# A change to a kernel

A Trainium2 kernel in Tile for eight cores. Each change is traced through the code before it is run; then its result is given, and at the end why.

## The inputs

From the reference program:

~~~python
kernel_name = 'mk_seq_postln_d1_jaxref_r8_846206'
~~~

The reference program's inputs, by name, type and shape, before any split over the cores:

~~~text
L0_attn_X: bfloat16 [2, 1024, 256]
L0_attn_ln_g: bfloat16 [256]
L0_attn_ln_b: bfloat16 [256]
L0_attn_Wq: bfloat16 [256, 256]
L0_attn_bq: bfloat16 [256]
L0_attn_Wk: bfloat16 [256, 256]
L0_attn_bk: bfloat16 [256]
L0_attn_Wv: bfloat16 [256, 256]
L0_attn_bv: bfloat16 [256]
L0_attn_Wo: bfloat16 [256, 256]
L0_attn_bo: bfloat16 [256]
L0_ffn_U: bfloat16 [8, 256, 64]
L0_ffn_V: bfloat16 [8, 64, 256]
L0_ffn_W1: bfloat16 [256, 256]
L0_ffn_b1: bfloat16 [256]
L0_ffn_W2: bfloat16 [256, 8]
L0_ffn_b2: bfloat16 [8]
~~~

## The kernel

This version passes the check below.

~~~python
import concourse.bass as bass
import concourse.tile as tile
from concourse import mybir
F32 = mybir.dt.float32
BF16 = mybir.dt.bfloat16
I32 = mybir.dt.int32
ALU = mybir.AluOpType
ACTF = mybir.ActivationFunctionType
AX = mybir.AxisListType
SHIFT = 33.0
FB_ENGINES = (mybir.EngineType.PE, mybir.EngineType.DVE, mybir.EngineType.Activation, mybir.EngineType.Pool, mybir.EngineType.SP)
NEG = -1.0e30
SUM_MIN, SUM_MAX = 1.0e-32, 1.0e36
ALL_OK = 0x45000000
def input_shard_spec():
    return {"L0_attn_X": ("core_a", None, None)}
def kernel(tc, ins, outs):
    nc = tc.nc
    X = ins["L0_attn_X"]
    out = outs[0]
    with tc.sbuf_pool(name="cst", bufs=1) as cst, tc.sbuf_pool(name="wk", bufs=2) as wk, \
            tc.sbuf_pool(name="pp", bufs=6) as pp, \
            tc.psum_pool(name="ps_s", bufs=2) as ps_s, tc.psum_pool(name="ps_m", bufs=2) as ps_m, \
            tc.psum_pool(name="ps_a", bufs=2) as ps_a, \
            tc.manual_schedule(engines={mybir.EngineType.PE, mybir.EngineType.Pool, mybir.EngineType.DVE, mybir.EngineType.Activation}):
        def T(shape, dt, name):
            return cst.tile(shape, dt, name=name)
        x2 = X[0, :, :]
        xT = [T([128, 2, 512], BF16, "xT%d" % n) for n in range(2)]
        xr = [T([128, 4, 256], BF16, "xr%d" % n) for n in range(2)]
        xo = T([128, 2, 1, 256], BF16, "xo")
        wq = T([128, 2, 256], BF16, "wq")
        wkk = T([128, 2, 256], BF16, "wkk")
        wv = T([128, 2, 256], BF16, "wv")
        wo = T([128, 2, 256], BF16, "wo")
        w1 = T([128, 2, 256], BF16, "w1")
        w2 = T([128, 2, 8], BF16, "w2")
        u_sb = T([128, 2, 8, 64], BF16, "u_sb")
        vT = T([128, 2, 512], BF16, "vT")
        g = T([128, 2], BF16, "g")
        b = T([128, 2], BF16, "b")
        bq = T([128, 2], BF16, "bq")
        bv = T([128, 2], BF16, "bv")
        b1 = T([128, 2], BF16, "b1")
        bo = T([1, 256], BF16, "bo")
        b2 = T([1, 8], BF16, "b2")
        def wap(n):
            return ins[n].rearrange("(t p) e -> p t e", p=128)
        def vap(n):
            return ins[n].rearrange("(t p) -> p t", p=128)
        def xr_load(n):
            nc.scalar.dma_start(out=xr[n][:], in_=x2[512 * n:512 * (n + 1), :].rearrange("(t p) d -> p t d", p=128))
        nc.gpsimd.dma_start(out=g[:], in_=vap("L0_attn_ln_g"))
        xr_load(0)
        nc.sync.dma_start(out=wkk[:], in_=wap("L0_attn_Wk"))
        nc.sync.dma_start_transpose(out=xT[0][:], in_=x2[0:512, :])
        nc.scalar.dma_start(out=wq[:], in_=wap("L0_attn_Wq"))
        nc.scalar.dma_start(out=wv[:], in_=wap("L0_attn_Wv"))
        nc.scalar.preload_act_table_set("natural_log_exp_and_others")
        onesb = T([128, 128], BF16, "onesb")
        ident = T([128, 128], BF16, "ident")
        cen = T([128, 2, 128], BF16, "cen")
        negt = T([128, 132], BF16, "negt")
        Lw = T([128, 132], BF16, "Lw")
        L = T([128, 128], BF16, "L")
        W01 = T([128, 132], BF16, "W01")
        M01 = T([128, 32], BF16, "M01")
        pidx = T([128, 1], I32, "pidx")
        m_eo = T([128, 2], F32, "m_eo")
        eps = T([128, 1], F32, "eps")
        vp = T([128, 8, 8, 48], BF16, "vp")
        gf = T([128, 2], F32, "gf")
        gd = T([128, 2], BF16, "gd")
        gq = T([128, 2, 256], BF16, "gq")
        gv = T([128, 2, 256], BF16, "gv")
        nc.vector.memset(onesb[:], 1.0)
        nc.vector.memset(cen[:, 1, :], -1.0 / 256)
        nc.vector.memset(eps[:], 1e-5)
        nc.gpsimd.iota(pidx[:], pattern=[[0, 1]], base=0, channel_multiplier=1)
        nc.gpsimd.affine_select(out=ident[:], in_=onesb[:], pattern=[[-1, 128]], compare_op=ALU.is_equal,
                                fill=0.0, base=0, channel_multiplier=1)
        nc.gpsimd.dma_start(out=b[:], in_=vap("L0_attn_ln_b"))
        nc.gpsimd.dma_start(out=bq[:], in_=vap("L0_attn_bq"))
        nc.gpsimd.tensor_scalar(out=cen[:, 0, :], in0=ident[:], scalar1=-1.0 / 256, scalar2=None, op0=ALU.add)
        nc.gpsimd.memset(negt[:], NEG)
        for r in range(4):
            nc.gpsimd.affine_select(out=Lw[32 * r:32 * r + 32, :], in_=negt[32 * r:32 * r + 32, :], pattern=[[1, 132]],
                                    compare_op=ALU.is_gt, fill=0.0, base=-3, channel_multiplier=-4)
        nc.gpsimd.memset(vp[:, 0:4, :, 16:32], 1.0)
        nc.gpsimd.dma_start(out=bv[:], in_=vap("L0_attn_bv"))
        nc.gpsimd.dma_start(out=b1[:], in_=vap("L0_ffn_b1"))
        nc.gpsimd.memset(vp[:, 4:8, :, 16:32], 1.0)
        nc.gpsimd.memset(W01[:], 1.0)
        nc.gpsimd.affine_select(out=W01[:], in_=W01[:], pattern=[[1, 132]], compare_op=ALU.is_ge, fill=0.0, base=0, channel_multiplier=-1)
        nc.gpsimd.dma_start(out=bo[:], in_=ins["L0_attn_bo"][:].unsqueeze(0))
        nc.gpsimd.dma_start(out=w2[:], in_=wap("L0_ffn_W2"))
        nc.gpsimd.dma_start(out=b2[:], in_=ins["L0_ffn_b2"][:].unsqueeze(0))
        Mw = T([128, 516], F32, "Mw")
        nc.gpsimd.memset(Mw[:], NEG)
        nc.gpsimd.affine_select(out=Mw[:], in_=Mw[:], pattern=[[1, 516]], compare_op=ALU.is_gt, fill=0.0, base=-3, channel_multiplier=-4)
        b1f = T([128, 2], F32, "b1f")
        nc.gpsimd.tensor_copy(out=b1f[:], in_=b1[:])
        xr_load(1)
        nc.sync.dma_start_transpose(out=xT[1][:], in_=x2[512:1024, :])
        nc.sync.dma_start(out=wo[:], in_=wap("L0_attn_Wo"))
        pid_sp = nc.sync.partition_id()
        c_sp = pid_sp % 4
        nc.sync.dma_start(
            out=xo[:],
            in_=x2.rearrange("(h p c) d -> p h c d", h=2, c=4)[:, :, bass.ds(c_sp, 1), :],
        )
        for t in range(2):
            nc.sync.dma_start(out=u_sb[:, t, :, :], in_=ins["L0_ffn_U"].rearrange("k (t p) r -> t p k r", p=128)[t])
        nc.sync.dma_start(out=w1[:], in_=wap("L0_ffn_W1"))
        nc.sync.dma_start_transpose(out=vT[:], in_=ins["L0_ffn_V"].rearrange("k r d -> (k r) d"))
        st = T([128, 8, 6], F32, "st")
        mv = T([128, 8, 2], F32, "mv")
        rk = T([128, 8], F32, "rk")
        rhi = T([128, 8], BF16, "rhi")
        rlo = T([128, 8], BF16, "rlo")
        lnv = T([128, 8], F32, "lnv")
        def stats_dve(ts):
            for t in ts:
                nc.vector.bn_stats(out=st[:, t, :], in_=xr[t // 4][:, t % 4, :])
        def aggr_dve(ts):
            for t in ts:
                nc.vector.bn_aggr(out=mv[:, t, :], in_=st[:, t, :])
        def stats_act(n):
            s = slice(4 * n, 4 * n + 4)
            nc.scalar.activation(out=lnv[:, s], in_=mv[:, s, 1], func=ACTF.Ln, bias=eps[:, 0:1])
            nc.scalar.activation(out=rk[:, s], in_=lnv[:, s], func=ACTF.Exp, scale=-0.5)
        def split(n):
            s = slice(4 * n, 4 * n + 4)
            nc.vector.tensor_copy(out=rhi[:, s], in_=rk[:, s])
            nc.vector.tensor_tensor(out=rlo[:, s], in0=rk[:, s], in1=rhi[:, s], op=ALU.subtract)
        def stile():
            return ps_s.tile([128, 2, 512], F32, name="s")
        def mtile(shape, dt=F32):
            return ps_m.tile(shape, dt, name="m")
        def atile():
            return ps_a.tile([128, 512], F32, name="acc")
        ck = T([128, 2, 256], BF16, "ck")
        cq = T([128, 2, 256], BF16, "cq")
        cv = T([128, 2, 256], BF16, "cv")
        kT = T([128, 2, 1024], BF16, "kT")
        qm = T([128, 2, 2, 256], BF16, "qm")
        cqv = T([128, 2], F32, "cqv")
        pbv = T([128, 2], F32, "pbv")
        cvb = T([128, 2], BF16, "cvb")
        def rB(n, p):
            for i in range(2):
                for t in range(4):
                    nc.tensor.matmul(p[:, 128 * t:128 * (t + 1)],
                                     lhsT=(rhi, rlo)[i][:, 4 * n + t:4 * n + t + 1].broadcast_to([128, 128]), rhs=ident[:],
                                     start=i == 0 and t == 0, stop=i == 1, skip_group_check=True)
        def kmm(n, T_, dst):
            for kt in range(2):
                nc.tensor.matmul(dst, lhsT=ck[:, kt, 128 * T_:128 * (T_ + 1)], rhs=xT[n][:, kt, :], start=kt == 0, stop=kt == 1)
        def qmm(h, T_, dst):
            for kt in range(2):
                nc.tensor.matmul(dst, lhsT=cq[:, kt, 128 * T_:128 * (T_ + 1)],
                                 rhs=xT[h][:, kt, :].rearrange("p (i c) -> p c i", c=4)[:, bass.ds(c_pe, 1), :],
                                 start=kt == 0, stop=kt == 1)
        def vmm(t, dst):
            for kt in range(2):
                nc.tensor.matmul(dst, lhsT=xT[t // 4][:, kt, 128 * (t % 4):128 * (t % 4 + 1)], rhs=cv[:, kt, :],
                                 start=kt == 0, stop=kt == 1)
        def vevac(t, src, eng):
            dst = vp[:, t, :, :].rearrange("p a (e x) -> p a e x", x=16)[:, :, 0:3:2, :]
            src = src.rearrange("p (a e d) -> p a e d", e=2, d=16)
            if eng is nc.scalar:
                nc.scalar.mul(out=dst, in_=src, mul=rk[:, t:t + 1])
            else:
                eng.tensor_scalar(out=dst, in0=src, scalar1=rk[:, t:t + 1], scalar2=None, op0=ALU.mult)
        def qevac(h, T_, q, rbs):
            qt = wk.tile([128, 1, 128], F32, name="qt")
            rown = rbs.rearrange("p (i c) -> p c i", c=4)[:, bass.ds(c_dve, 1), :]
            nc.vector.tensor_tensor(out=qt[:], in0=q, in1=rown, op=ALU.mult)
            for e in range(2):
                nc.vector.tensor_scalar(out=qm[:, T_, e, 128 * h:128 * (h + 1)], in0=qt[:, 0, :], scalar1=cqv[:, T_:T_ + 1],
                                        scalar2=m_eo[:, e:e + 1], op0=ALU.add, op1=ALU.mult)
        def dummy(dst, n, width=512):
            for _ in range(n):
                nc.tensor.matmul(dst[:, 0:width], lhsT=onesb[:], rhs=onesb[:, 0:1].broadcast_to([128, width]), start=True, stop=True)
        if True:
            sA, sB = stile(), stile()
            dummy(sA[:, 1, :], 10)
            pid_pe = nc.tensor.partition_id()
            c_pe = pid_pe % 4
            pid_dve = nc.vector.partition_id()
            c_dve = pid_dve % 4
            nc.vector.tensor_scalar(out=pidx[:], in0=pidx[:], scalar1=16, scalar2=None, op0=ALU.bitwise_and)
            nc.vector.tensor_scalar(out=m_eo[:, 0:1], in0=pidx[:], scalar1=0.0, scalar2=None, op0=ALU.is_equal)
            nc.vector.tensor_scalar(out=m_eo[:, 1:2], in0=pidx[:], scalar1=0.0, scalar2=None, op0=ALU.is_gt)
            nc.vector.tensor_copy(out=gf[:], in_=g[:])
            nc.vector.tensor_scalar(out=gd[:], in0=g[:], scalar1=1.0 / 256, scalar2=None, op0=ALU.mult)
            pc_k = atile()
            for kt in range(2):
                nc.tensor.matmul(pc_k[:, 0:256], lhsT=gd[:, kt:kt + 1].broadcast_to([128, 128]), rhs=wkk[:, kt, :],
                                 start=kt == 0, stop=kt == 1)
            dummy(sA[:, 1, :], 3)
            stats_dve(range(4))
            aggr_dve(range(4))
            def center(dst, src, ps):
                pc = ps.rearrange("p (m e) -> p m e", m=2)
                for mt in range(2):
                    for kt in range(2):
                        nc.tensor.matmul(pc[:, mt, :], lhsT=cen[:, 0 if mt == kt else 1, :], rhs=src[:, kt, :],
                                         start=kt == 0, stop=kt == 1)
                nc.scalar.copy(out=dst[:], in_=pc)
            for t in range(2):
                nc.scalar.mul(out=gq[:, t, :], in_=wq[:, t, :], mul=gf[:, t:t + 1])
            stats_act(0)
            for t in range(2):
                nc.vector.scalar_tensor_tensor(out=ck[:, t, :], in0=wkk[:, t, :], scalar=gf[:, t:t + 1], in1=pc_k[:, 0:256],
                                               op0=ALU.mult, op1=ALU.subtract)
            center(cq, gq, sA[:, 0, :])
            split(0)
            for t in range(2):
                nc.vector.tensor_scalar(out=gv[:, t, :], in0=wv[:, t, :], scalar1=gf[:, t:t + 1], scalar2=None, op0=ALU.mult)
            pb = mtile([128, 4])
            for i, w in enumerate((wq, wv)):
                for T_ in range(2):
                    for kt in range(2):
                        nc.tensor.matmul(pb[:, 2 * i + T_:2 * i + T_ + 1], lhsT=w[:, kt, 128 * T_:128 * (T_ + 1)], rhs=b[:, kt:kt + 1],
                                         start=kt == 0, stop=kt == 1)
            rb0, rbs0 = atile(), T([128, 512], F32, "rbs0")
            rB(0, rb0)
            nc.scalar.copy(out=rbs0[:], in_=rb0[:])
            kmm(0, 0, sB[:, 0, :])
            pq0 = atile()
            pq0v = pq0[:, 0:256].rearrange("p (t i) -> p t i", t=2)
            for T_ in range(2):
                qmm(0, T_, pq0v[:, T_:T_ + 1, :])
            pcv = mtile([128, 512])
            center(cv, gv, pcv[:])
            nc.vector.tensor_copy(out=L[:].unsqueeze(1), in_=Lw[:, bass.ds(3 - c_dve, 128)].unsqueeze(1))
            nc.vector.tensor_tensor(out=cqv[:], in0=pb[:, 0:2], in1=bq[:], op=ALU.add)
            nc.vector.tensor_copy(out=pbv[:], in_=pb[:, 2:4])
            stats_dve(range(4, 5))
            nc.vector.tensor_tensor(out=kT[:, 0, 0:512], in0=sB[:, 0, :], in1=rbs0[:], op=ALU.mult)
            qevac(0, 0, pq0v[:, 0:1, :], rbs0[:])
            kt1 = mtile([128, 512])
            kmm(0, 1, kt1[:])
            pv = {}
        def f_m01():
            nc.vector.tensor_copy(out=M01[:].unsqueeze(2),
                                  in_=W01[:, bass.ds(c_dve, 128)].rearrange("p (x c) -> p x c", c=4)[:, :, 0:1])
        def f_mask(k):
            def f():
                for o, w in ((0, 128), (224, 64)):
                    blk = P_t[k][:, :, o:o + 2 * w].rearrange("p r (s x) -> p r s x", s=2)[:, :, :, 0:32]
                    nc.gpsimd.tensor_tensor(out=blk, in0=blk, in1=M01[:].unsqueeze(1).unsqueeze(1).broadcast_to([128, 4, 2, 32]), op=ALU.mult)
            return f
        def f_kq1():
            nc.vector.tensor_tensor(out=kT[:, 1, 0:512], in0=kt1[:], in1=rbs0[:], op=ALU.mult)
            qevac(0, 1, pq0v[:, 1:2, :], rbs0[:])
        def f_vm(t):
            def f():
                if t % 2 == 0:
                    pv[t // 2] = mtile([128, 2, 256])
                vmm(t, pv[t // 2][:, t % 2, :])
            return f
        def f_ve(t):
            return lambda: vevac(t, pv[t // 2][:, t % 2, :], nc.vector)
        def f_st():
            stats_dve(range(5, 8))
            aggr_dve(range(4, 8))
        def f_act1():
            stats_act(1)
        def f_split():
            split(1)
        uT = T([128, 4, 256], BF16, "uT")
        rbs1 = T([128, 512], F32, "rbs1")
        pq1 = []
        def f_qmm1():
            pq1.append(mtile([128, 2, 128]))
            for T_ in range(2):
                qmm(1, T_, pq1[0][:, T_:T_ + 1, :])
        def f_rb1():
            nc.vector.tensor_tensor(out=cvb[:], in0=pbv[:], in1=bv[:], op=ALU.add)
            p = atile()
            rB(1, p)
            nc.vector.tensor_copy(out=rbs1[:], in_=p[:])
        def f_q1(T_):
            return lambda: qevac(1, T_, pq1[0][:, T_:T_ + 1, :], rbs1[:])
        xob = T([128, 2, 256], BF16, "xob")
        def f_cbo():
            p = mtile([128, 512])
            for T_ in range(2):
                nc.tensor.matmul(p[:, 0:256], lhsT=cvb[:, T_:T_ + 1].broadcast_to([128, 128]), rhs=wo[:, T_, :], start=T_ == 0, stop=False)
            nc.tensor.matmul(p[:, 0:256], lhsT=onesb[0:1, :], rhs=bo[:], start=False, stop=True)
            nc.vector.tensor_tensor(out=xob[:], in0=xo[:, :, 0, :], in1=p[:, 0:256].unsqueeze(1).broadcast_to([128, 2, 256]), op=ALU.add)
        def f_k1(T_):
            def f():
                pk = mtile([128, 512])
                kmm(1, T_, pk[:])
                nc.vector.tensor_tensor(out=kT[:, T_, 512:1024], in0=pk[:], in1=rbs1[:], op=ALU.mult)
            return f
        def f_v1(tt):
            def f():
                pv = mtile([128, 2, 256])
                for j in range(2):
                    vmm(2 * tt + j, pv[:, j, :])
                for j in range(2):
                    vevac(2 * tt + j, pv[:, j, :], nc.vector)
            return f
        def f_u(jj):
            def f():
                pu = mtile([128, 2, 256], BF16)
                for j in range(2):
                    for dt in range(2):
                        nc.tensor.transpose(pu[:, j, 128 * dt:128 * (dt + 1)],
                                            u_sb[:, dt, 4 * jj + 2 * j:4 * jj + 2 * j + 2, :].rearrange("p k r -> p (k r)"), ident[:])
                nc.vector.tensor_copy(out=uT[:, 2 * jj:2 * jj + 2, :], in_=pu[:])
            return f
        yo = [T([128, 256], BF16, "y0"), T([128, 256], BF16, "y1")]
        avs = [T([128, 2, 128], BF16, "av%d" % h) for h in range(2)]
        recs = [T([128, 2, 2, 4], F32, "rec%d" % h) for h in range(2)]
        pairs = []
        order = [(0, T_, e, 0) for T_ in range(2) for e in range(2)]
        order += [(1, T_, e, c) for c in range(2) for T_ in range(2) for e in range(2)]
        for h, T_, e, c in order:
            segs, off = [], 0
            for t in range(4 * c, 4 * c + 4):
                c0 = 32 * (t - 4 * h) if t // 4 == h else 0
                segs.append((t, c0, 128 - c0, off))
                off += 128 - c0
            pairs.append((h, T_, e, segs, off, e == 0 and c == 0, e == 1 and c == h))
        S_t, P_t, acc_t = {}, {}, {}
        PE_MASK = {11}
        def dum(n, width=256):
            def f():
                if (0, 0) not in acc_t:
                    acc_t[0, 0] = atile()
                for _ in range(n):
                    nc.tensor.matmul(acc_t[0, 0][:, 256:256 + width], lhsT=onesb[:], rhs=onesb[:, 0:1].broadcast_to([128, width]), start=True, stop=True)
            return f
        def emit_S(k, rp):
            h, T_, e, segs, width, first, last = pairs[k]
            if rp == 0:
                P_t[k] = pp.tile([128, 4, 512], BF16, name="P")
            S = stile()
            for (t, c0, w, off) in segs:
                diag = t // 4 == h and k in PE_MASK
                for rr in range(2):
                    r = 2 * rp + rr
                    nc.tensor.matmul(S[:, rr, off:off + w], lhsT=kT[32 * r:32 * r + 32, T_, 128 * t:128 * (t + 1)],
                                     rhs=qm[32 * r:32 * r + 32, T_, e, 128 * h + c0:128 * h + c0 + w],
                                     start=True, stop=not diag, skip_group_check=True)
                if diag:
                    for rr in range(2):
                        r = 2 * rp + rr
                        nc.tensor.matmul(S[:, rr, off:off + 32], lhsT=L[32 * r:32 * r + 32, :],
                                         rhs=ident[32 * r:32 * r + 32, 32 * r:32 * r + 32], start=False, stop=True,
                                         skip_group_check=True)
            nc.scalar.activation(out=P_t[k][:, 2 * rp:2 * rp + 2, 0:width], in_=S[:, :, 0:width], func=ACTF.Exp,
                                 scale=0.25, bias=-SHIFT)
        def emit_PV(k):
            h, T_, e, segs, width, first, last = pairs[k]
            if first and (h, T_) not in acc_t:
                acc_t[h, T_] = atile()
            acc = acc_t[h, T_]
            P = P_t[k]
            for (t, c0, w, off) in segs:
                for r in range(4):
                    nc.tensor.matmul(acc[32 * r:32 * r + 32, 128 * e + c0:128 * e + c0 + w],
                                     lhsT=vp[:, t, 4 * T_ + r, 16 * e:16 * e + 32], rhs=P[:, r, off:off + w],
                                     start=first and t == 0, stop=True, skip_group_check=True, tile_position=(0, 32 * r))
        def fin(h, T_):
            def f():
                acc = acc_t[h, T_]
                tt = wk.tile([128, 288], F32, name="tt")
                avn = wk.tile([128, 4, 2, 16], BF16, name="avn")
                rec = recs[h][:, T_, :, :]
                nc.vector.transpose(out=tt[:, 0:256], in_=acc[:, 0:256])
                nc.vector.reciprocal(out=rec, in_=tt[:, 16:240].rearrange("p (e x) -> p e x", e=2)[:, :, 0:97:32])
                nc.vector.tensor_tensor(out=avn[:].rearrange("p b e d -> p e b d"),
                                        in0=tt[:].rearrange("p (e x) -> p e x", e=2)[:, :, 0:128].rearrange("p e (b x) -> p e b x", x=32)[:, :, :, 0:16],
                                        in1=rec.unsqueeze(3).broadcast_to([128, 2, 4, 16]), op=ALU.mult)
                nc.vector.transpose(out=avs[h][:, T_, :], in_=avn[:].rearrange("p b e d -> p (b e d)"))
            return f
        def ln_tiles(nm):
            return wk.tile([128, 2], F32, name=nm + "m"), wk.tile([128, 1], F32, name=nm + "r")
        def ln_a(src, mr, nm, bias):
            s6 = wk.tile([128, 6], F32, name=nm + "s")
            l = wk.tile([128, 1], F32, name=nm + "l")
            nc.vector.bn_stats(out=s6[:], in_=src)
            nc.vector.bn_aggr(out=mr[0][:], in_=s6[:])
            nc.scalar.activation(out=l[:], in_=mr[0][:, 1:2], func=ACTF.Ln, bias=bias)
            nc.scalar.activation(out=mr[1][:], in_=l[:], func=ACTF.Exp, scale=-0.5)
        def ln_b(src, mr, dst):
            nc.vector.tensor_scalar(out=dst, in0=src, scalar1=mr[0][:, 0:1], scalar2=mr[1][:, 0:1],
                                    op0=ALU.subtract, op1=ALU.mult)
        shares = {}
        def tail(h, redo=False, share=None):
            def pm(big=False):
                if h == 1 and big and not redo:
                    return stile()[:, 0, :]
                return mtile([128, 512])[:]
            po = pm(True)[:, 0:256]
            x1 = wk.tile([128, 256], BF16, name="x1")
            x1T = wk.tile([128, 2, 128], BF16, name="x1T")
            hT = wk.tile([128, 2, 128], BF16, name="hT")
            nm = wk.tile([128, 1], F32, name="nm")
            ex = wk.tile([128, 8], BF16, name="ex")
            es = wk.tile([128, 1], F32, name="es")
            vxs = wk.tile([128, 512], F32, name="vxs")
            ee = wk.tile([128, 1], F32, name="ee")
            x1e = wk.tile([128, 256], BF16, name="x1e")
            vx = wk.tile([128, 4, 128], BF16, name="vx")
            mr1 = ln_tiles("l1")
            mr2 = share[1] if share else ln_tiles("l2")
            def s0():
                nc.tensor.matmul(po, lhsT=ident[:], rhs=xob[:, h, :], start=True, stop=False)
            def s1():
                for T_ in range(2):
                    nc.tensor.matmul(po, lhsT=avs[h][:, T_, :], rhs=wo[:, T_, :], start=False, stop=T_ == 1)
                ln_a(po, mr1, "l1", eps[:, 0:1])
            def s1b():
                ln_b(po, mr1, x1[:])
            def s2():
                pt = mtile([128, 2, 128], BF16)
                for dt in range(2):
                    nc.tensor.transpose(pt[:, dt, :], x1[:, 128 * dt:128 * (dt + 1)], ident[:])
                nc.vector.tensor_copy(out=x1T[:], in_=pt[:])
            def s3():
                ph = [pm(True)[:, 0:128], pm()[:, 0:128]]
                for mt in range(2):
                    for kt in range(2):
                        nc.tensor.matmul(ph[mt], lhsT=w1[:, kt, 128 * mt:128 * (mt + 1)], rhs=x1T[:, kt, :],
                                         start=kt == 0, stop=kt == 1)
                    if h == 1 and mt == 1:
                        nc.scalar.activation(out=hT[:, mt, :], in_=ph[mt], func=ACTF.Relu, bias=b1f[:, mt:mt + 1])
                    else:
                        nc.vector.tensor_scalar(out=hT[:, mt, :], in0=ph[mt], scalar1=b1f[:, mt:mt + 1], scalar2=0.0,
                                                op0=ALU.add, op1=ALU.max)
            def s4():
                pl = mtile([128, 8])
                nc.tensor.matmul(pl[:], lhsT=onesb[0:1, :], rhs=b2[:], start=True, stop=False)
                for mt in range(2):
                    nc.tensor.matmul(pl[:], lhsT=hT[:, mt, :], rhs=w2[:, mt, :], start=False, stop=mt == 1)
                pvx = pm(True)
                for j in range(4):
                    for kt in range(2):
                        nc.tensor.matmul(pvx[:, 128 * j:128 * (j + 1)], lhsT=vT[:, kt, 128 * j:128 * (j + 1)], rhs=x1T[:, kt, :],
                                         start=kt == 0, stop=kt == 1)
                nc.vector.tensor_reduce(out=nm[:], in_=pl[:], axis=AX.X, op=ALU.max, negate=True)
                nc.scalar.activation(out=ex[:], in_=pl[:], func=ACTF.Exp, bias=nm[:])
                if h == 0:
                    nc.vector.tensor_copy(out=vxs[:], in_=pvx)
                else:
                    nc.scalar.copy(out=vxs[:], in_=pvx)
                nc.vector.tensor_reduce(out=es[:], in_=ex[:], axis=AX.X, op=ALU.add)
                nc.vector.tensor_scalar(out=x1e[:], in0=x1[:], scalar1=es[:], scalar2=None, op0=ALU.mult)
                nc.vector.scalar_tensor_tensor(out=ee[:], in0=es[:], scalar=1e-5, in1=es[:], op0=ALU.mult, op1=ALU.mult)
            peb = []
            def s5():
                p = mtile([128, 512])
                peb.append(p)
                for k in range(8):
                    nc.tensor.matmul(p[64 * (k % 2):64 * (k % 2) + 64, 128 * (k // 2):128 * (k // 2 + 1)],
                                     lhsT=ex[:, k:k + 1].broadcast_to([128, 64]),
                                     rhs=ident[:], start=True, stop=True, skip_group_check=True)
                for jj in range(2):
                    nc.vector.tensor_tensor(out=vx[:, 2 * jj:2 * jj + 2, :].rearrange("p a b -> p (a b)"),
                                            in0=p[:, 256 * jj:256 * (jj + 1)], in1=vxs[:, 256 * jj:256 * (jj + 1)], op=ALU.mult)
            def s6():
                pf = share[0] if share else pm(True)[:, 0:256]
                if not redo or h == 0:
                    shares[h] = (pf, mr2)
                nc.tensor.matmul(pf, lhsT=ident[:], rhs=x1e[:], start=True, stop=False)
                for j in range(4):
                    nc.tensor.matmul(pf, lhsT=vx[:, j, :], rhs=uT[:, j, :], start=False, stop=j == 3)
                ln_a(pf, mr2, "l2", ee[:, 0:1])
            def s7():
                ln_b(shares[h][0], mr2, yo[h][:])
            return [s0, s1, s1b, s2, s3, s4, s5, s6, s7]
        ok = [T([128, 2, 2, 4], BF16, "ok%d" % h) for h in range(2)]
        okn = [T([1, 1], F32, "okn%d" % h) for h in range(2)]
        flag = {}
        def guard(h, T_):
            def f():
                a = wk.tile([128, 2, 4], F32, name="ga")
                c = wk.tile([128, 2, 4], F32, name="gc")
                rec = recs[h][:, T_, :, :]
                nc.gpsimd.tensor_scalar(out=a[:], in0=rec, scalar1=1.0 / SUM_MAX, scalar2=None, op0=ALU.is_ge)
                nc.gpsimd.tensor_scalar(out=c[:], in0=rec, scalar1=1.0 / SUM_MIN, scalar2=None, op0=ALU.is_le)
                nc.gpsimd.tensor_tensor(out=ok[h][:, T_, :, :], in0=a[:], in1=c[:], op=ALU.mult)
            return f
        def guard_sum(h):
            def f():
                p = mtile([1, 16])
                nc.tensor.matmul(p[:], lhsT=onesb[:, 0:1], rhs=ok[h][:].rearrange("p a b c -> p (a b c)"), start=True, stop=True)
                nc.vector.tensor_reduce(out=okn[h][:], in_=p[:], axis=AX.X, op=ALU.add)
            return f
        def load_flag(h):
            def f():
                flag[h] = nc.values_load(okn[h][:].bitcast(I32), engines=FB_ENGINES, min_val=0, max_val=ALL_OK,
                                         skip_runtime_bounds_check_because="the count of a 0/1 tile lies in its bounds")
            return f
        xnm, xsm, xP, xPT = T([128, 1], F32, "xnm"), T([128, 1], F32, "xsm"), T([128, 2, 512], BF16, "xP"), T([128, 4, 128], BF16, "xPT")
        xq, xV = T([128, 4, 128], BF16, "xq"), T([128, 8, 224], BF16, "xV")
        xS, mk = T([128, 2, 512], F32, "xS"), T([128, 512], F32, "mk")
        qflat = qm[:].rearrange("p t e i -> p (t e) i")
        vflat = vp[:].rearrange("p t a x -> p t (a x)")
        def exact(h):
            n = 512 * (h + 1)
            xSf, xPf = xS[:].rearrange("p a b -> p (a b)")[:, 0:n], xP[:].rearrange("p a b -> p (a b)")[:, 0:n]
            nc.vector.tensor_copy(out=mk[:].unsqueeze(1), in_=Mw[:, bass.ds(3 - c_dve, 512)].unsqueeze(1))
            nc.vector.memset(avs[h][:], 0.0)
            nc.vector.memset(xq[:], 0.0)
            with tc.For_i(0, 4, 1) as i:
                T_ = i // 2
                acc = atile()
                for r in range(4):
                    R = slice(32 * r, 32 * r + 32)
                    nc.vector.tensor_copy(out=xq[R, r:r + 1, :], in_=qflat[R, bass.ds(i, 1), 128 * h:128 * h + 128])
                nc.vector.tensor_copy(out=xV[:, 0:4 * h + 4, 0:176], in_=vflat[:, 0:4 * h + 4, bass.ds(192 * T_ + 16 * (i % 2), 176)])
                nc.vector.memset(xV[:, 0:4 * h + 4, bass.ds(16 - 16 * (i % 2), 192)].rearrange("p t (r x) -> p t r x", x=48)[:, :, :, 0:16], 0.0)
                for r in range(4):
                    R = slice(32 * r, 32 * r + 32)
                    for c in range(h + 1):
                        S = mtile([128, 512])
                        nc.tensor.matmul(S[:].unsqueeze(1), lhsT=xq[:, r, :], rhs=kT[:, bass.ds(T_, 1), 512 * c:512 * c + 512],
                                         start=True, stop=True)
                        if c == h:
                            nc.vector.tensor_tensor(out=xS[:, c, :], in0=S[:], in1=mk[:], op=ALU.add)
                        else:
                            nc.vector.tensor_copy(out=xS[:, c, :], in_=S[:])
                    nc.vector.tensor_reduce(out=xnm[:], in_=xSf, axis=AX.X, op=ALU.max, negate=True)
                    nc.vector.tensor_scalar(out=xnm[:], in0=xnm[:], scalar1=0.25, scalar2=None, op0=ALU.mult)
                    nc.scalar.activation(out=xPf, in_=xSf, func=ACTF.Exp, scale=0.25, bias=xnm[:])
                    nc.vector.tensor_reduce(out=xsm[:], in_=xPf, axis=AX.X, op=ALU.add)
                    nc.vector.reciprocal(out=xsm[:], in_=xsm[:])
                    nc.vector.tensor_scalar(out=xPf, in0=xPf, scalar1=xsm[:], scalar2=None, op0=ALU.mult)
                    for c in range(h + 1):
                        pt = mtile([128, 4, 128], BF16)
                        for j in range(4):
                            nc.tensor.transpose(pt[:, j, :], xP[:, c, 128 * j:128 * (j + 1)], ident[:])
                        nc.vector.tensor_copy(out=xPT[:], in_=pt[:])
                        for j in range(4):
                            nc.tensor.matmul(acc[R, 0:128], lhsT=xV[:, 4 * c + j, 48 * r:48 * r + 32],
                                             rhs=xPT[:, j, :], start=c == 0 and j == 0, stop=c == h and j == 3,
                                             skip_group_check=True, tile_position=(0, 32 * r))
                av = avs[h][:, bass.ds(T_, 1), :]
                nc.vector.tensor_tensor(out=av, in0=acc[:, 0:128].unsqueeze(1), in1=av, op=ALU.add)
        tails = {}
        def start_tail(h, n):
            def f():
                tails[h] = tail(h)
                for i in range(n):
                    tails[h][i]()
            return f
        def st_(h, i):
            return lambda: tails[h][i]()
        def f_dummy(n, width=512):
            def f():
                d = mtile([128, 512])
                dummy(d, n, width)
            return f
        def fallback(h, n):
            load_flag(h)()
            with tc.If(flag[h] < ALL_OK, preferred_fallthrough_block=False):
                exact(h)
                ts = tail(h, True, shares[1] if h else None)
                for i in range(n):
                    ts[i]()
        ev = [T([128, 8, 256], BF16, "ev0"), T([128, 8, 256], BF16, "ev1")]
        def gather(h):
            with tc.collective(replica_groups=[list(range(8))], shared_outs=[ev[h][:]], sems=1) as cc:
                inc = cc.remote_dma_broadcast_einops(ev[h][:], yo[h][:], remote_sem=cc.sems[0], repeat="R p f -> S p R f")
                cc.wait_inc(cc.sems[0], inc, acquire=[ev[h][:]])
            dst = out.rearrange("b (h p c) d -> h p b (c d)", h=2, p=128, c=4)[h]
            (nc.sync if h == 0 else nc.scalar).dma_start(out=dst, in_=ev[h][:].rearrange("p (b c) d -> p b (c d)", b=2))
        def S(k, rp):
            return lambda: emit_S(k, rp)
        def PV(k):
            return lambda: emit_PV(k)
        seq = [dum(4), S(0, 0), S(0, 1), f_m01, f_mask(0), f_st, f_kq1, f_vm(0), dum(1), S(1, 0), f_vm(1), S(1, 1), f_act1, f_mask(1), f_split, f_ve(0), f_ve(1), dum(3),
               S(2, 0), f_qmm1, S(2, 1), f_mask(2), dum(1), f_rb1, f_q1(0),
               S(3, 0), dum(2), S(3, 1), f_mask(3), f_vm(2), f_vm(3), f_ve(2), f_ve(3), dum(3),
               S(4, 0), dum(2), S(4, 1), f_q1(1), dum(2), PV(0), dum(1),
               S(5, 0), PV(1), fin(0, 0), guard(0, 0), S(5, 1), PV(2), PV(3), fin(0, 1), guard(0, 1),
               S(6, 0), f_k1(0), S(6, 1), PV(4), f_cbo,
               S(7, 0), f_k1(1), S(7, 1), PV(5), f_v1(2), guard_sum(0),
               S(8, 0), PV(6), S(8, 1), f_mask(8), f_v1(3), start_tail(0, 2),
               S(9, 0), PV(7), S(9, 1), f_mask(9), f_u(0), st_(0, 2),
               S(10, 0), PV(8), S(10, 1), f_mask(10), f_u(1), st_(0, 3),
               S(11, 0), PV(9), fin(1, 0), guard(1, 0), S(11, 1), st_(0, 4), PV(10), st_(0, 5), start_tail(1, 1), PV(11), fin(1, 1), guard(1, 1), st_(0, 6), st_(0, 7), st_(0, 8)]
        for f in seq:
            f()
        tails[1][1]()
        fallback(0, 9)
        gather(0)
        tails[1][2]()
        tails[1][3]()
        guard_sum(1)()
        tails[1][4]()
        tails[1][5]()
        tails[1][6]()
        tails[1][7]()
        fallback(1, 8)
        tails[1][8]()
        gather(1)
~~~

## The check

Each version is built for the chip and then run in the instruction-level simulator with its race detector on. The run must end, and the outputs must be finite and agree with the reference within bounds. A version can fail by a data race, a semaphore race, a deadlock, NaN or inf, wrong values, a read of memory that it has not written, or a refusal by the build. The simulator fills memory that was never written with NaN and refuses most reads of bytes that still belong to an earlier tile. Tile gives a tile its slot at its first write; tiles of one tag take their slots in the order in which the code first writes them, while other ready work may be reordered; a deadlock over slots is found when the kernel is built.

## Change 1, to the kernel above

~~~diff
--- before.py
+++ after.py
@@ -382,11 +382,12 @@
             return f
         def ln_tiles(nm):
             return wk.tile([128, 2], F32, name=nm + "m"), wk.tile([128, 1], F32, name=nm + "r")
-        def ln_a(src, mr, nm, bias):
+        def ln_s(src, mr, nm):
             s6 = wk.tile([128, 6], F32, name=nm + "s")
-            l = wk.tile([128, 1], F32, name=nm + "l")
             nc.vector.bn_stats(out=s6[:], in_=src)
             nc.vector.bn_aggr(out=mr[0][:], in_=s6[:])
+        def ln_a(mr, nm, bias):
+            l = wk.tile([128, 1], F32, name=nm + "l")
             nc.scalar.activation(out=l[:], in_=mr[0][:, 1:2], func=ACTF.Ln, bias=bias)
             nc.scalar.activation(out=mr[1][:], in_=l[:], func=ACTF.Exp, scale=-0.5)
         def ln_b(src, mr, dst):
@@ -398,7 +399,7 @@
                 if h == 1 and big and not redo:
                     return stile()[:, 0, :]
                 return mtile([128, 512])[:]
-            po = pm(True)[:, 0:256]
+            pos_ = {}
             x1 = wk.tile([128, 256], BF16, name="x1")
             x1T = wk.tile([128, 2, 128], BF16, name="x1T")
             hT = wk.tile([128, 2, 128], BF16, name="hT")
@@ -412,13 +413,17 @@
             mr1 = ln_tiles("l1")
             mr2 = share[1] if share else ln_tiles("l2")
             def s0():
+                po = pos_["o"] = pm(True)[:, 0:256]
                 nc.tensor.matmul(po, lhsT=ident[:], rhs=xob[:, h, :], start=True, stop=False)
             def s1():
+                po = pos_["o"]
                 for T_ in range(2):
                     nc.tensor.matmul(po, lhsT=avs[h][:, T_, :], rhs=wo[:, T_, :], start=False, stop=T_ == 1)
-                ln_a(po, mr1, "l1", eps[:, 0:1])
+                ln_s(po, mr1, "l1")
+            def s1a():
+                ln_a(mr1, "l1", eps[:, 0:1])
             def s1b():
-                ln_b(po, mr1, x1[:])
+                ln_b(pos_["o"], mr1, x1[:])
             def s2():
                 pt = mtile([128, 2, 128], BF16)
                 for dt in range(2):
@@ -436,46 +441,48 @@
                         nc.vector.tensor_scalar(out=hT[:, mt, :], in0=ph[mt], scalar1=b1f[:, mt:mt + 1], scalar2=0.0,
                                                 op0=ALU.add, op1=ALU.max)
             def s4():
-                pl = mtile([128, 8])
+                pl = pos_["l"] = mtile([128, 8])
                 nc.tensor.matmul(pl[:], lhsT=onesb[0:1, :], rhs=b2[:], start=True, stop=False)
                 for mt in range(2):
                     nc.tensor.matmul(pl[:], lhsT=hT[:, mt, :], rhs=w2[:, mt, :], start=False, stop=mt == 1)
-                pvx = pm(True)
+                pvx = pos_["vx"] = pm(True)
                 for j in range(4):
                     for kt in range(2):
                         nc.tensor.matmul(pvx[:, 128 * j:128 * (j + 1)], lhsT=vT[:, kt, 128 * j:128 * (j + 1)], rhs=x1T[:, kt, :],
                                          start=kt == 0, stop=kt == 1)
-                nc.vector.tensor_reduce(out=nm[:], in_=pl[:], axis=AX.X, op=ALU.max, negate=True)
-                nc.scalar.activation(out=ex[:], in_=pl[:], func=ACTF.Exp, bias=nm[:])
-                if h == 0:
-                    nc.vector.tensor_copy(out=vxs[:], in_=pvx)
-                else:
-                    nc.scalar.copy(out=vxs[:], in_=pvx)
+            def s4n():
+                nc.vector.tensor_reduce(out=nm[:], in_=pos_["l"][:], axis=AX.X, op=ALU.max, negate=True)
+                nc.scalar.activation(out=ex[:], in_=pos_["l"][:], func=ACTF.Exp, bias=nm[:])
+                nc.scalar.copy(out=vxs[:], in_=pos_["vx"])
+            def s4e():
                 nc.vector.tensor_reduce(out=es[:], in_=ex[:], axis=AX.X, op=ALU.add)
                 nc.vector.tensor_scalar(out=x1e[:], in0=x1[:], scalar1=es[:], scalar2=None, op0=ALU.mult)
                 nc.vector.scalar_tensor_tensor(out=ee[:], in0=es[:], scalar=1e-5, in1=es[:], op0=ALU.mult, op1=ALU.mult)
-            peb = []
             def s5():
-                p = mtile([128, 512])
-                peb.append(p)
+                p = pos_["e"] = mtile([128, 512])
                 for k in range(8):
                     nc.tensor.matmul(p[64 * (k % 2):64 * (k % 2) + 64, 128 * (k // 2):128 * (k // 2 + 1)],
                                      lhsT=ex[:, k:k + 1].broadcast_to([128, 64]),
                                      rhs=ident[:], start=True, stop=True, skip_group_check=True)
+            def s5v():
                 for jj in range(2):
                     nc.vector.tensor_tensor(out=vx[:, 2 * jj:2 * jj + 2, :].rearrange("p a b -> p (a b)"),
-                                            in0=p[:, 256 * jj:256 * (jj + 1)], in1=vxs[:, 256 * jj:256 * (jj + 1)], op=ALU.mult)
+                                            in0=pos_["e"][:, 256 * jj:256 * (jj + 1)], in1=vxs[:, 256 * jj:256 * (jj + 1)], op=ALU.mult)
             def s6():
                 pf = share[0] if share else pm(True)[:, 0:256]
+                pos_["f"] = pf
                 if not redo or h == 0:
                     shares[h] = (pf, mr2)
                 nc.tensor.matmul(pf, lhsT=ident[:], rhs=x1e[:], start=True, stop=False)
                 for j in range(4):
                     nc.tensor.matmul(pf, lhsT=vx[:, j, :], rhs=uT[:, j, :], start=False, stop=j == 3)
-                ln_a(pf, mr2, "l2", ee[:, 0:1])
+            def s6s():
+                ln_s(pos_["f"], mr2, "l2")
+            def s6a():
+                ln_a(mr2, "l2", ee[:, 0:1])
             def s7():
                 ln_b(shares[h][0], mr2, yo[h][:])
-            return [s0, s1, s1b, s2, s3, s4, s5, s6, s7]
+            return dict(s0=s0, s1=s1, s1a=s1a, s1b=s1b, s2=s2, s3=s3, s4=s4, s4n=s4n, s4e=s4e, s5=s5, s5v=s5v, s6=s6, s6s=s6s, s6a=s6a, s7=s7)
         ok = [T([128, 2, 2, 4], BF16, "ok%d" % h) for h in range(2)]
         okn = [T([1, 1], F32, "okn%d" % h) for h in range(2)]
         flag = {}
@@ -546,26 +553,26 @@
                 av = avs[h][:, bass.ds(T_, 1), :]
                 nc.vector.tensor_tensor(out=av, in0=acc[:, 0:128].unsqueeze(1), in1=av, op=ALU.add)
         tails = {}
-        def start_tail(h, n):
-            def f():
-                tails[h] = tail(h)
-                for i in range(n):
-                    tails[h][i]()
-            return f
-        def st_(h, i):
-            return lambda: tails[h][i]()
+        def t_(h, *names):
+            def f():
+                if h not in tails:
+                    tails[h] = tail(h)
+                for n in names:
+                    tails[h][n]()
+            return f
         def f_dummy(n, width=512):
             def f():
                 d = mtile([128, 512])
                 dummy(d, n, width)
             return f
-        def fallback(h, n):
+        def fallback(h):
             load_flag(h)()
             with tc.If(flag[h] < ALL_OK, preferred_fallthrough_block=False):
                 exact(h)
                 ts = tail(h, True, shares[1] if h else None)
-                for i in range(n):
-                    ts[i]()
+                for n in ts:
+                    if h == 0 or n != "s7":
+                        ts[n]()
         ev = [T([128, 8, 256], BF16, "ev0"), T([128, 8, 256], BF16, "ev1")]
         def gather(h):
             with tc.collective(replica_groups=[list(range(8))], shared_outs=[ev[h][:]], sems=1) as cc:
@@ -581,25 +588,17 @@
                S(2, 0), f_qmm1, S(2, 1), f_mask(2), dum(1), f_rb1, f_q1(0),
                S(3, 0), dum(2), S(3, 1), f_mask(3), f_vm(2), f_vm(3), f_ve(2), f_ve(3), dum(3),
                S(4, 0), dum(2), S(4, 1), f_q1(1), dum(2), PV(0), dum(1),
-               S(5, 0), PV(1), fin(0, 0), guard(0, 0), S(5, 1), PV(2), PV(3), fin(0, 1), guard(0, 1),
-               S(6, 0), f_k1(0), S(6, 1), PV(4), f_cbo,
-               S(7, 0), f_k1(1), S(7, 1), PV(5), f_v1(2), guard_sum(0),
-               S(8, 0), PV(6), S(8, 1), f_mask(8), f_v1(3), start_tail(0, 2),
-               S(9, 0), PV(7), S(9, 1), f_mask(9), f_u(0), st_(0, 2),
-               S(10, 0), PV(8), S(10, 1), f_mask(10), f_u(1), st_(0, 3),
-               S(11, 0), PV(9), fin(1, 0), guard(1, 0), S(11, 1), st_(0, 4), PV(10), st_(0, 5), start_tail(1, 1), PV(11), fin(1, 1), guard(1, 1), st_(0, 6), st_(0, 7), st_(0, 8)]
+               S(5, 0), PV(1), fin(0, 0), guard(0, 0), S(5, 1), PV(2),
+               S(6, 0), PV(3), fin(0, 1), guard(0, 1), S(6, 1), f_k1(0), PV(4),
+               S(7, 0), f_k1(1), PV(5), S(7, 1), f_v1(2),
+               S(8, 0), PV(6), S(8, 1), f_mask(8), f_v1(3),
+               S(9, 0), PV(7), f_cbo, S(9, 1), f_mask(9), t_(0, "s0", "s1"), guard_sum(0),
+               S(10, 0), PV(8), f_u(0), t_(0, "s1a"), S(10, 1), f_mask(10), t_(0, "s1b", "s2"), f_u(1),
+               S(11, 0), PV(9), fin(1, 0), guard(1, 0), t_(0, "s3"), S(11, 1), PV(10), t_(1, "s0"), t_(0, "s4", "s4n"),
+               PV(11), fin(1, 1), guard(1, 1), t_(0, "s4e"), t_(1, "s1"), t_(0, "s5"), t_(1, "s1a"), t_(0, "s5v"),
+               t_(1, "s1b"), t_(0, "s6"), t_(1, "s2"), t_(0, "s6s", "s6a"), t_(1, "s3"), t_(0, "s7"), guard_sum(1),
+               t_(1, "s4", "s4n"), lambda: fallback(0), lambda: gather(0), t_(1, "s4e", "s5", "s5v", "s6", "s6s", "s6a"),
+               lambda: fallback(1), t_(1, "s7")]
         for f in seq:
             f()
-        tails[1][1]()
-        fallback(0, 9)
-        gather(0)
-        tails[1][2]()
-        tails[1][3]()
-        guard_sum(1)()
-        tails[1][4]()
-        tails[1][5]()
-        tails[1][6]()
-        tails[1][7]()
-        fallback(1, 8)
-        tails[1][8]()
         gather(1)
~~~

### Trace

1. The hunks in order.
 - `ln_a` splits into `ln_s` (DVE `bn_stats`, `bn_aggr`) and `ln_a` (Act Ln, Exp). The tiles allocated in the two functions have wk tags `l1s`, `l1l`, `l2s`, `l2l`.
 - `po` moves from tail construction into `s0`, through the dict `pos_`. This touches tags "m" (h=0 and redo) and "s" (h=1).
 - `s4` splits into `s4`, `s4n`, `s4e`, and the h=0 `vxs` copy moves from DVE to Act. `s5` and `s6` split too, and `tail` returns a dict.
 - `t_` replaces `start_tail` and `st_`; `fallback` loops over the dict and skips `"s7"` for h=1.
 - `seq` is reordered: among others `f_cbo`, `guard_sum`, `f_u`, `PV(3)` and all tail stages move, and tail 1 interleaves with tail 0. Tail 1 through `s4n` now precedes `fallback(0)`.

2. Names. Each `pos_` key has a writer before its readers: "o" in `s0` before `s1`/`s1b`, "l" and "vx" in `s4` before `s4n`, "e" in `s5` before `s5v`, "f" in `s6` before `s6s`. In `seq`, tail 0 is called s0, s1, s1a, s1b, s2, s3, s4, s4n, s4e, s5, s5v, s6, s6s, s6a, s7. Tail 1 has the same order, with `s7` last. The dict lists them in that order, so the redo is in order too. `t_` builds `tail(h)` at its first call, `"s0"`. No call to `start_tail` or `st_` remains.

3. Operands. `nc.scalar.copy(out=vxs[:], in_=pos_["vx"])` is a ScalarE read of fp32 PSUM into SBUF, which the Trainium skill's PSUM page allows. `s5v` has one PSUM and one SBUF input, as before. The `scale=-0.5` and bias tiles are unchanged.

4. P slots (`bufs=6`). `S(6,0)` needs `PV(0)`'s release, `S(7,0)` needs `PV(1)`, `S(8,0)` needs `PV(2)` and `S(9,0)` needs `PV(3)`. `PV(3)` now sits after `S(6,0)`, well before `S(9,0)`. `S(11,0)` needs `PV(5)`, placed in row 7. All are earlier in PE order.

5. Tag "acc", two slots. acc(0,0) exists from `dum`. acc(0,1) is first written in `PV(2)`, after `f_rb1`'s tile has been copied. acc(1,0) at `PV(4)` needs `fin(0,0)`, earlier. acc(1,1) at `PV(6)` needs `fin(0,1)`, which is in row 6. Both come before their dependants on DVE, and each `fin` waits only on earlier PVs. This closes.

6. Tag "m", two slots; this is where interleaving could deadlock. The first writes are: k1(0), k1(1), v1(2), v1(3), cbo, po0, guard_sum(0), u(0), then `s1b` reads po0, pt0, u(1).
 - po0 is held from `s0` to `s1b`. guard_sum(0) takes the slot of cbo, freed by the `xob` add.
 - Question: does u(0) find a slot? po0 is still live. The guard tile's only reader is `nc.vector.tensor_reduce(out=okn[h][:], in_=p[:]...)`, earlier on DVE, so that slot comes free.
 - A strict rotation would give u(0) po0's slot. The release, `s1b`, follows u(0)'s own `tensor_copy` on DVE, so that would be a cycle. However, Tile allocates slots from a free pool at first write, and the free slot is the guard tile's. No cycle arises under that rule.

7. Tag "m" onward. `s1b` frees po0. pt0 and u(1) use one slot each, with DVE copies following. ph0 and ph1 of tail 0 are both "m" and need pt0 and u(1) copied: true. pl0 and pvx0 need the two ReLU reads. p of `s5` needs pl0 or pvx0 read by `s4n` on Act: earlier. pf0 takes the other slot and is held to `s7`.
 - pt1 (tail 1 `s2`) then needs p, read by `s5v`, earlier on DVE.
 - `t_(1, "s3")` puts ph[1] in "m". pf0 is held, but pt1 was copied by `x1T`, earlier. Even if it waited for `s7`, `s7` needs only `s6a` on Act and the first ReLU on DVE, neither behind ph[1].
 - guard_sum(1) and pl1 follow `s7`, so slots are available.

8. Tag "s". po1 is first written after `S(11, 1)`, and needs S(11,0) read by its exp. ph[0] of tail 1 takes S(11,1)'s slot. pvx1 needs po1 read by `t_(1, "s1b")`, earlier. pf1 needs ph[0] read, earlier. pf1 stays live through `fallback(1)`, whose redo uses only "m" and "acc" and the shared pf1.

9. Cross-engine order. Act sees exp S(10,0), `s1a`, exp S(10,1). `s1a` needs the bn ops after PE's `s1`, which precede S(10,0). For `s0` and `s1`, avs[0] comes from `fin(0,0)` and, in row 6, `fin(0,1)`, and xob from `f_cbo`, just before. `f_cbo` reads cvb from `f_rb1`. uT, needed in `s6`, is complete by row 10. `S(10,1)` on PE waits only on exp S(9,1), not on `s1a`.

10. wk tags (two slots) across `fallback(0)`. x1(1), ex(1) and vxs(1) are live there, to be read by `s4e(1)`, `s5(1)` and `s5v(1)`. Redo 0 needs a third tile of each. x1(0) was last read in `s4e(0)`, ex(0) in `s5(0)` and vxs(0) in `s5v(0)`, all earlier, so slot 0 is free. es, ee, x1e and vx of tail 1 are first written after the redo; the order is tail 0, redo 0, tail 1, redo 1, and each third tile finds tail 0's released. l2m and l2r of tail 0 end at `s7(0)`. Redo 1 shares tail 1's `mr2`, while x1(1) and the rest have been read by `s6a(1)`. All close.

11. Fallback semantics. Redo 0 sets `shares[0]` to its own pf and runs `"s7"`, rewriting yo[0] before `gather(0)`. Redo 1 skips `"s7"`; it writes `share[0]` and `mr2`, which the later `t_(1, "s7")` reads through `shares[1]`. `shares[1]` is set by `s6(1)`, before `fallback(1)`. guard_sum(0) and guard_sum(1) each precede their `load_flag`, with `guard(h, 1)` earlier on Pool.

12. PSUM groups. po1's start in `s0` and its continuation in `s1` are separated by tail 0's and `PV(11)`'s matmuls, but those go to "m" and "acc" banks. po0's four matmuls are adjacent in `seq`. No other group's start falls in an open group's bank, so no partial sum is lost.

13. Weighing: values and arithmetic are unchanged, readers follow writers, and each slot demand has an earlier release. The riskiest access is u(0)'s first write while po0 is live; `guard_sum`'s `tensor_reduce`, emitted before it, frees the slot. The remaining danger is a slot deadlock if allocation rotated strictly. The forecast is a pass.

Verdict before the run: it passes the check (chance of passing: 82 in 100).

### Result

The version passed the check.

## Why change 1 passed

A near version deadlocked:

~~~text
concourse.bass_interp.DeadlockException: Deadlock detected!
Tile m_1127 (needed by I-1104, BassTileConditionalBlock from kernel.py::570) is waiting for a slot of tag 'm' (without tag= or offset=, a tile's tag is its name) of pool 'ps_m' (bufs=2); only 1 of that tag's slots is held (by m_1084), but this control-flow block can't start until as many are free as its body uses.
If the tiles on a line above must be live at the same time, raise bufs= for their tag or give some of them another tag.
Core 0, ins I-1285, InstRemoteDMABroadcastHostgenTriggerAnt from kernel.py::578 deadlocked waiting for instruction I-1104, BassTileConditionalBlock from kernel.py::570 to start in instruction I-1285
[cut]
~~~

From that version to this one:

~~~diff
--- before.py
+++ after.py
@@ -598,5 +598,5 @@
                PV(11), fin(1, 1), guard(1, 1), t_(0, "s4e"), t_(1, "s1"), t_(0, "s5"), t_(1, "s1a"), t_(0, "s5v"),
                t_(1, "s1b"), t_(0, "s6"), t_(1, "s2"), t_(0, "s6s", "s6a"), t_(1, "s3"), t_(0, "s7"), guard_sum(1),
-               t_(1, "s4"), lambda: fallback(0), lambda: gather(0), t_(1, "s4n", "s4e", "s5", "s5v", "s6", "s6s", "s6a"),
+               t_(1, "s4", "s4n"), lambda: fallback(0), lambda: gather(0), t_(1, "s4e", "s5", "s5v", "s6", "s6s", "s6a"),
                lambda: fallback(1), t_(1, "s7")]
         for f in seq:
~~~

The place most likely to break is `fallback(0)`, a `tc.If` whose body draws tag "m" of `ps_m` (`bufs=2`). The message gives the rule: the block "can't start until as many are free as its body uses". The body needs both slots; in the redo `s4`, for example, `pl` and `pvx` are both `mtile`s, and neither is read before `s4n`.

What may span the block decides the case. In `s4` of tail 1, `pl = pos_["l"] = mtile([128, 8])` takes an "m" slot, while `pvx` comes from `stile()` and takes none. The readers of `pl` are the reduce and the Exp in `s4n`. Here `t_(1, "s4", "s4n")` stands before `fallback(0)`, so `pl` is released first. `pf` of tail 0 ends at `t_(0, "s7")`, and the `guard_sum(1)` tile at its reduce.

The near version placed `s4n` behind `fallback(0)` and `gather(0)`. One slot stayed held, by `m_1084`: it is that `pl`, the only "m" tile whose readers stand behind the block. Its release came after the block, and the block waited for the release. The broadcast I-1285 then waited for block I-1104. The build found this cycle, so no program existed to reach a chip.

In the kernel before the change, one stage both wrote and read `pl`, and tail 1's `s4` ran wholly after `fallback(0)`.

The trace in hindsight. The forecast was right, but no step tested the rule that decides it. Step 7 stops at "guard_sum(1) and pl1 follow `s7`, so slots are available" and never asks whether `pl` of tail 1 is released before `fallback(0)`, or that the block needs both "m" slots. Step 8 considers a live tile only across `fallback(1)`; step 10 covers only wk tags.

Step 12 is false in "po0's four matmuls": there are three, one in `s0` and two in `s1`. Its conclusion stands. Step 11 is inexact in one detail: `s7` reads `pf` through `shares[1]`, but takes `mr2` directly from its own tail.

Step 13 calls `u(0)` the riskiest access; the near run failed at the conditional block instead. The pass settles step 6's doubt about a cycle there. Step 6 rested on free-pool allocation.

To carry over. When a stage that fills a PSUM tile is split from its reader and moved across a `tc.If`, check, for each tag that the body uses, that the tiles still unread at the block, other than those that the body itself uses, leave as many slots as the body uses.
